# A change to a kernel

A Trainium2 kernel in raw Bass. Each change is traced through the code before it is run; then its result is given, and at the end why.

## The inputs

From the reference program:

~~~python
kernel_name = 'mk_seq_postln_d1_jaxref_r4_ce4fcf'
_drawn_inputs = setup_inputs
def setup_inputs(seed: int=0):
    np.random.seed(seed)
    _w = jnp.asarray
    def _L0_attn_setup():
        import jax, jax.numpy as jnp
        import numpy as np
        B, N, D = (2, 512, 256)
        H, FD, HD = (16, 16, 64)
        ENC = 128
        EPS = 1e-12
        RD = 4.0
        RRD = 2.0
        R2 = float(np.sqrt(2.0))
        def taylor_exp(x):
            x2 = (x[..., :, None] * x[..., None, :]).reshape(*x.shape[:-1], FD * FD) / R2
            return jnp.concatenate([jnp.ones_like(x[..., :1]), x / RRD, x2 / RD], axis=-1)
        key = jax.random.key(seed)
        ks = jax.random.split(key, 7)
        s = 1.0 / np.sqrt(D)
        x = jax.random.normal(ks[0], (B, N, D), dtype=jnp.float32)
        Wq = jax.random.normal(ks[1], (H * FD, D), dtype=jnp.float32) * s
        Wk = jax.random.normal(ks[2], (H * FD, D), dtype=jnp.float32) * s
        Wv = jax.random.normal(ks[3], (H * HD, D), dtype=jnp.float32) * s
        Wk_enc = jax.random.normal(ks[4], (H * FD, D), dtype=jnp.float32) * s
        Wv_enc = jax.random.normal(ks[5], (H * HD, D), dtype=jnp.float32) * s
        Wout = jax.random.normal(ks[6], (D, H * HD), dtype=jnp.float32) * s
        return {'x': x, 'Wq': Wq, 'Wk': Wk, 'Wv': Wv, 'Wk_enc': Wk_enc, 'Wv_enc': Wv_enc, 'Wout': Wout}
    _L0_attn_in = _L0_attn_setup()
    def _L0_ffn_setup():
        import jax, jax.numpy as jnp
        import numpy as np
        E, H, I = (8, 256, 1024)
        B, S = (4, 512)
        key = jax.random.key(seed)
        k0, k1, k2, k3 = jax.random.split(key, 4)
        s = 0.02
        return {'hidden_states': jax.random.normal(k0, (B, S, H), dtype=jnp.float32), 'w1': jax.random.normal(k1, (E, H, I), dtype=jnp.float32) * s, 'b1': jnp.zeros((E, I), dtype=jnp.float32), 'w2': jax.random.normal(k2, (E, I, H), dtype=jnp.float32) * s, 'b2': jnp.zeros((E, H), dtype=jnp.float32), 'wr': jax.random.normal(k3, (H, E), dtype=jnp.float32) * s, 'br': jnp.zeros((E,), dtype=jnp.float32)}
    _L0_ffn_in = _L0_ffn_setup()
    _d = {'L0_attn_x': _L0_attn_in['x'], 'L0_attn_Wq': _L0_attn_in['Wq'], 'L0_attn_Wk': _L0_attn_in['Wk'], 'L0_attn_Wv': _L0_attn_in['Wv'], 'L0_attn_Wk_enc': _L0_attn_in['Wk_enc'], 'L0_attn_Wv_enc': _L0_attn_in['Wv_enc'], 'L0_attn_Wout': _L0_attn_in['Wout'], 'L0_ffn_w1': _L0_ffn_in['w1'], 'L0_ffn_b1': _L0_ffn_in['b1'], 'L0_ffn_w2': _L0_ffn_in['w2'], 'L0_ffn_b2': _L0_ffn_in['b2'], 'L0_ffn_wr': _L0_ffn_in['wr'], 'L0_ffn_br': _L0_ffn_in['br']}
    _x0 = _d['L0_attn_x']
    _d['L0_attn_x'] = jax.random.normal(jax.random.fold_in(jax.random.key(seed), 1), (8, 512, 256), dtype=_x0.dtype)
    del _x0
    return _d
def setup_inputs(seed=0):
    import zlib
    import numpy as np
    out = dict(_drawn_inputs(seed))
    spreads = {'L0_ffn_b1': (0.0, 0.409), 'L0_ffn_b2': (0.0, 0.1), 'L0_ffn_br': (0.0, 0.1)}
    factors = {}
    for name, (base, spread) in spreads.items():
        noise = np.random.default_rng([zlib.crc32(name.encode()), seed]).standard_normal(out[name].shape)
        drawn = base * np.exp(spread * noise) if base else spread * noise
        out[name] = jnp.asarray(drawn.astype(out[name].dtype))
    for name, factor in factors.items():
        out[name] = (out[name] * factor).astype(out[name].dtype)
    return out
~~~

## The kernel

This version passes the check below. Parts that the changes do not touch are left out, as marked.

~~~python
from contextlib import ExitStack
import numpy as np
import concourse.bass as bass
from concourse import mybir
F32 = mybir.dt.float32
F32R = mybir.dt.float32r
BF16 = mybir.dt.bfloat16
I32 = mybir.dt.int32
ALU = mybir.AluOpType
ACT = mybir.ActivationFunctionType
AX = mybir.AxisListType
P = 128
B, N, D = 8, 512, 256
H, FD, HD = 16, 16, 64
NT = N // P
KD = D // P
PAIRS = H // 2
PM = 4
NK = N + P
E, I = 8, 1024
TOK = B * N
TT = TOK // P
IC = I // P
SLOTS = TT + E - 1
CQ = float(1.0 / (4.0 * np.sqrt(2.0)))
HALF_ROOT = float(np.sqrt(0.5))
EPS_Z, EPS_LN = 1e-12, 1e-5
SKIP = 2 * TOK
UNITS, GAPS, WIDTH = 4, 32, 1792
UNIT_BLOCKS = [[(NT, 0, 0)], [(0, 0, 0)], [(3, 384, 0), (1, 128, 128)], [(2, 256, 0)]]
UNIT_AT, UNIT_COLS = [0, 512, 1024, 1536], [512, 512, 512, 256]
FIXED, FIXES = [1, 3, 5, 7], 7
RING, ATT, INV = 4, 12, 4
V_LATE_AT = {0: 0, 2: 1, 4: 2, 5: 3, 6: 4}
QK_AT = {10: 0, 12: 1, 14: 2, 16: 3, 18: 4}
OUT_AT = {15: 0, 20: 1, 21: 2, 22: 3}
V_EARLY_AT = {23: 0, 24: 1, 25: 2, 26: 3, 27: 4}
TURN_AT, ROUTER_AT = {28: 0, 29: 1}, 30
XH_GAP, XL_GAP = 7, 8
INVERT_GAP, NORM_GAP, MOMENTS_GAP, CENTRE_GAP, RSTD_GAP = 1, 6, 24, 26, 25
COPY_UNIT, DEN_UNIT = 3, 2
QH = N // 2
def piece_numbers():
    order = []
    for b in range(B):
        for g in range(GAPS):
            if g in V_LATE_AT:
                order.append((b, "v", NT + 1 + V_LATE_AT[g]))
            if g in QK_AT and b + 1 < B:
                order.append((b + 1, "qk", QK_AT[g]))
            if g in OUT_AT and b > 0:
                order.append((b - 1, "out", OUT_AT[g]))
            if g in V_EARLY_AT and b + 1 < B:
                order.append((b + 1, "v", V_EARLY_AT[g]))
            if g in TURN_AT and b > 0:
                order.append((b - 1, "turn", TURN_AT[g]))
            if g == ROUTER_AT and b > 0:
                order.append((b - 1, "router", 0))
    order += [(B - 1, "turn", k) for k in range(2)] + [(B - 1, "router", 0)]
    return {key: n for n, key in enumerate(order)}
PIECE_NO = piece_numbers()
def attention_and_experts(nc, xT_in, x_in, wqk_in, wv_in, wo_in, w1_in, b1_in, w2_in, b2_in, wr_in, br_in, out):
    ybuf = nc.dram_tensor("attention_rows", [TOK + 1, D], F32).ap()
    inv_rows = nc.dram_tensor("inv_rows", [H, N], F32).ap()
    k_rows = nc.dram_tensor("k_rows", [2, H, 4, FD, NK], F32).ap()
    q_rows = nc.dram_tensor("q_rows", [2, H, 4, FD, N], F32).ap()
    with ExitStack() as ctx:
        def sem(name):
            return ctx.enter_context(nc.semaphore(name))
        logits = ctx.enter_context(nc.sbuf_tensor("logits", [P, TT, E], F32))
        ident = ctx.enter_context(nc.sbuf_tensor("ident", [P, P], F32))
        tables = (
            ctx.enter_context(nc.sbuf_tensor("falling", [P, E], F32)),
            ctx.enter_context(nc.sbuf_tensor("tile_starts", [P, TT], F32)),
            ctx.enter_context(nc.sbuf_tensor("count128", [P, P], F32)),
            ctx.enter_context(nc.sbuf_tensor("before", [P, P], BF16)),
            ctx.enter_context(nc.sbuf_tensor("ones", [P, P], BF16)),
            ctx.enter_context(nc.sbuf_tensor("ones32", [P, TT], F32)),
# ... lines 79 to 82 left out
def attention(nc, sem, xT_in, x_in, wqk_in, wv_in, wo_in, wr_in, br_in, ybuf, inv_rows, k_rows, q_rows,
              logits, ident, tables):
    falling, tile_starts, count128, before, ones, ones32 = tables
    with ExitStack() as ctx:
        def sb(name, shape, dt=F32):
            return ctx.enter_context(nc.sbuf_tensor(name, shape, dt))
        def ps(name, shape):
            return ctx.enter_context(nc.psum_tensor(name, shape, F32))
# ... lines 91 to 98 left out
        kh, kl = sb("kh", [P, 2, NK], F32R), sb("kl", [P, 2, NK], F32R)
        qop = sb("qop", [P, RING, N], F32R)
        kop = sb("kop", [P, RING, NK], F32R)
        values = sb("values", [P, NT + 1, I])
        w = sb("w", [P, 2, 2, WIDTH])
        wsum = sb("wsum", [P, 2, 2, N])
        att = sb("att", [P, ATT, N])
        den_sb = sb("den_sb", [P, QH])
        inv = sb("inv", [P, INV, N])
        y = sb("y", [P, NT, D])
        yT = sb("yT", [P, NT * KD, P])
        mask = sb("mask", [P, 2 * P])
        onehot = sb("onehot", [P, 63])
        of_pair = sb("of_pair", [P, PAIRS])
        of_group = sb("of_group", [P, 2, P])
        stats = sb("stats", [P, NT, 6])
        mv = sb("mv", [P, NT, 2])
        eps, minus_half = sb("y_eps", [P, 1]), sb("y_minus_half", [P, 1])
        rstd = sb("rstd", [P, NT])
        zrow = den_sb[0:1, :]
        slot = [ps("slot0", [P, 2, N]), ps("slot1", [P, 2, N])]
        osum = [ps("osum0", [P, N]), ps("osum1", [P, N])]
        den = ps("den", [P, N])
        piece = ps("piece", [P, N])
        w_loaded = [sem(f"w_loaded{i}") for i in range(7)]
        small_loaded = sem("small_loaded")
        w_split = sem("w_split")
        consts, zeroed, filled, router_made = sem("consts"), sem("zeroed"), sem("filled"), sem("router_tables")
        xT_loaded, y_loaded = sem("xT_loaded"), sem("y_loaded")
        x_split = sem("x_split")
        kq_sent = sem("kq_sent")
        op_ready = [sem(f"op_ready{i}") for i in range(RING // 2)]
        scored, squared, w_ready, wsummed = sem("scored"), sem("squared"), sem("w_ready"), sem("wsummed")
        weighed, att_copied = sem("weighed"), sem("att_copied")
        den_full, den_copied = sem("den_full"), sem("den_copied")
        inverted, inv_out = sem("inverted"), sem("inv_out")
        inv_loaded = [sem(f"inv_loaded{i}") for i in range(INV // 2)]
        normalised = sem("normalised")
        piece_full, piece_read = sem("piece_full"), sem("piece_read")
        qk_hi = sem("qk_hi")
        first_full, first_low, first_copied = sem("first_full"), sem("first_low"), sem("first_copied")
        paired, picked, spread, out_full, out_read = (sem(n) for n in ("paired", "picked", "spread", "out_full",
                                                                       "out_read"))
        y_step, rstd_step, y_ready = sem("y_step"), sem("rstd_step"), sem("y_ready")
        y_stored = sem("y_stored")
        STEPS = 2 * NT
        first_bank = [slot[0][:, 0, :], slot[0][:, 1, :], slot[1][:, 0, :], slot[1][:, 1, :], osum[0][:, :],
                      osum[1][:, :], den[:, :], piece[:, :], osum[0][:, :], osum[1][:, :]]
        spread_bank = [den, osum[0]]
        def staged(n):
            return att[:, 8 + n, :] if n < 3 else att[:, 2 * (n - 3):2 * (n - 3) + 2, :]
        def out_bank(t):
            return slot[t // 2][:, t % 2, 0:D]
        def nth(b, kind, i):
            return PIECE_NO[b, kind, i]
        block = ctx.enter_context(nc.Block())
        @block.sync
        def _(sp):
            def load_x(b):
                if b > 0:
                    sp.wait_ge(x_split, 2 * b)
                sp.dma_start(xT[:, :, :], xT_in[b]).then_inc(xT_loaded, 16)
            def load_rows(b):
                if b > 0:
                    sp.wait_ge(y_stored, 16 * b)
                    sp.wait_ge(piece_full, nth(b - 1, "turn", 1) + 1)
                sp.dma_start(y[:, :, :], x_in[b]).then_inc(y_loaded, 16)
            def send(b, m):
                if b >= 2:
                    for r in range(RING // 2):
                        sp.wait_ge(op_ready[r], 64 * (b - 1))
                heads = slice(8 * m, 8 * m + 8)
                def low_made(i):
                    if b == 0:
                        sp.wait_ge(first_low, i + 1)
                    else:
                        sp.wait_ge(piece_read, nth(b, "qk", i) + 1)
                sp.wait_ge(qk_hi, 5 * b + 3 * m + 1)
# ... lines 177 to 187 left out
            def gather(b, g):
                n = b * PAIRS // 2 + g
                sp.wait_ge(kq_sent, 128 * (2 * b + g // 2 + 1))
                if n >= RING // 2:
                    sp.wait_ge(scored, UNITS * 2 * (n - RING // 2 + 1))
                at, heads = n * 2 % RING, slice(4 * g, 4 * g + 4)
                sp.dma_start(kop[:, at:at + 2, :].bitcast(F32),
                             k_rows[b % 2, heads].rearrange("(p s) c i n -> (s c i) p n", p=2))\
                    .then_inc(op_ready[n % 2], 16)
                sp.dma_start(qop[:, at:at + 2, :].bitcast(F32),
                             q_rows[b % 2, heads].rearrange("(p s) c i n -> (s c i) p n", p=2))\
                    .then_inc(op_ready[n % 2], 16)
            def store_inverse(b):
                sp.wait_ge(inverted, b + 1)
                if b > 0:
                    for i in range(len(inv_loaded)):
                        sp.wait_ge(inv_loaded[i], 32 * b * PAIRS // (2 * len(inv_loaded)))
                for s in range(2):
                    for c in range(2):
                        at = 32 * (2 * s + c)
                        sp.dma_start(inv_rows[PAIRS * s:PAIRS * s + PAIRS, QH * c:QH * c + QH],
                                     den_sb[at:at + PAIRS, :]).then_inc(inv_out, 16)
            def load_inverse(b, g):
                n = b * PAIRS // 2 + g
                if n >= INV // 2:
                    sp.wait_ge(normalised, 2 * (n - INV // 2 + 1))
                at = 2 * n % INV
                sp.wait_ge(inv_out, 64 * (b + 1))
                for s in range(2):
                    rows = inv_rows[PAIRS * s + 2 * g:PAIRS * s + 2 * g + 2, :]
                    sp.dma_start(inv[HD * s:HD * s + HD, at:at + 2, :],
                                 rows.partition_broadcast(HD)).then_inc(inv_loaded[n % (INV // 2)], 16)
            def store_rows(b):
                sp.wait_ge(y_ready, NT * (b + 1))
                sp.dma_start(ybuf[1:TOK + 1, :].rearrange("(b t p) d -> b p t d", p=P, t=NT)[b],
                             y[:, :, :]).then_inc(y_stored, 16)
            load_x(0)
            for n in range(7):
                src = wqk_in[:, n, :] if n < 3 else wv_in[:, n - 3, :]
                sp.dma_start(staged(n), src).then_inc(w_loaded[n], 16)
            for m in range(2):
# ... lines 229 to 259 left out
        def _(pool):
# ... lines 261 to 268 left out
            pool.affine_select(out=ident[:, :], in_=ident[:, :], compare_op=ALU.not_equal, fill=1.0, base=0,
                               pattern=[[-1, P]], channel_multiplier=1).then_inc(consts, 1)
            pool.affine_select(out=mask[:, :].rearrange("p (b c) -> p b c", b=2),
                               in_=mask[:, :].rearrange("p (b c) -> p b c", b=2), compare_op=ALU.is_ge, fill=0.0,
                               base=0, pattern=[[0, 2], [1, P]], channel_multiplier=-1).then_inc(consts, 1)
            pool.memset(onehot[:, 31:32], 1.0).then_inc(consts, 1)
            groups = of_group[:, :, :].rearrange("p c (s n) -> p c s n", s=2)
            pool.affine_select(out=groups, in_=groups, compare_op=ALU.is_ge, fill=0.0, base=0,
                               pattern=[[-32, 2], [-64, 2], [0, HD]], channel_multiplier=1).then_inc(consts, 1)
            pool.wait_ge(consts, 4)
            pool.affine_select(out=groups, in_=groups, compare_op=ALU.is_ge, fill=0.0, base=31,
                               pattern=[[32, 2], [64, 2], [0, HD]], channel_multiplier=-1).then_inc(consts, 1)
            pool.iota(falling[:, :], [[-1, E]], base=E, channel_multiplier=0,
                      allow_small_or_imprecise_dtypes=True).then_inc(router_made, 1)
            pool.iota(tile_starts[:, :], [[P, TT]], base=0, channel_multiplier=0,
                      allow_small_or_imprecise_dtypes=True).then_inc(router_made, 1)
            pool.iota(count128[:, :], [[1, P]], base=0, channel_multiplier=0,
                      allow_small_or_imprecise_dtypes=True).then_inc(router_made, 1)
            pool.memset(ones32[:, :], 1.0).then_inc(router_made, 1)
            pool.memset(ones[:, :], 1.0).then_inc(router_made, 1)
            pool.memset(before[:, :], 1.0).then_inc(router_made, 1)
            pool.wait_ge(router_made, 6)
            pool.affine_select(out=before[:, :], in_=before[:, :], compare_op=ALU.is_gt, fill=0.0, base=0,
                               pattern=[[1, P]], channel_multiplier=-1).then_inc(router_made, 1)
            def add_blocks(n, u):
                src, dst = w[:, n % 2, :, :], wsum[:, n % 2, :, :]
                pool.wait_ge(w_ready, FIXES * n + FIXED[u])
                if u == 1:
                    if n >= 2:
                        pool.wait_ge(den_full, n - 1)
                    pool.tensor_tensor(dst, src[:, :, 0:N], src[:, :, N:2 * N], ALU.add).then_inc(wsummed, 1)
                elif u == 2:
                    pool.wait_ge(wsummed, 4 * n + 1)
                    pool.tensor_tensor(dst[:, :, P:N], dst[:, :, P:N], src[:, :, 2 * N + P:3 * N],
                                       ALU.add).then_inc(wsummed, 1)
                    pool.wait_ge(wsummed, 4 * n + 2)
                    pool.tensor_tensor(dst[:, :, 3 * P:N], dst[:, :, 3 * P:N], src[:, :, 2 * N:2 * N + P],
                                       ALU.add).then_inc(wsummed, 1)
                else:
                    pool.wait_ge(wsummed, 4 * n + 3)
                    pool.tensor_tensor(dst[:, :, 2 * P:N], dst[:, :, 2 * P:N], src[:, :, 3 * N:WIDTH],
                                       ALU.add).then_inc(wsummed, 1)
            def deviation(b):
                pool.wait_ge(y_step, STEPS * (b + 1))
                pool.tensor_tensor(rstd[:, :], mv[:, :, 1], eps[:, :].to_broadcast([P, NT]),
                                   ALU.add).then_inc(rstd_step, 1)
                pool.wait_ge(rstd_step, 2 * b + 1)
                pool.tensor_tensor(rstd[:, :], rstd[:, :], minus_half[:, :].to_broadcast([P, NT]),
                                   ALU.pow).then_inc(rstd_step, 1)
            for u in range(1, UNITS):
                add_blocks(0, u)
            for b in range(B):
                for g in range(GAPS):
                    n, u = b * PAIRS + g // UNITS + 1, g % UNITS
                    if n < B * PAIRS and u > 0:
                        add_blocks(n, u)
                    if b > 0 and g == RSTD_GAP:
                        deviation(b - 1)
            deviation(B - 1)
        @block.scalar
        def _(act):
            def square(n, u):
                at, cols = UNIT_AT[u], UNIT_COLS[u]
                act.wait_ge(scored, UNITS * n + u + 1)
                if n >= 2:
                    act.wait_ge(weighed, UNITS * (n - 2) + u + 1)
                    act.wait_ge(wsummed, 4 * (n - 1))
                act.activation(w[:, n % 2, :, at:at + cols], slot[u % 2][:, :, 0:cols], ACT.Square,
                               bias=HALF_ROOT).then_inc(squared, 1)
            def copy_first(t):
                act.wait_ge(first_full, 5 + t + 1)
                act.activation(values[:, t, 0:512], first_bank[5 + t], ACT.Copy).then_inc(first_copied, 1)
            def copy_values(b, c, t):
                act.wait_ge(piece_full, nth(b, "v", 5 * c + t) + 1)
                act.activation(values[:, t, 512 * c:512 * c + 512], piece[:, :], ACT.Copy).then_inc(piece_read, 1)
            def high_qk(b, i):
                if b == 0:
                    act.wait_ge(first_full, i + 1)
                else:
                    act.wait_ge(piece_full, nth(b, "qk", i) + 1)
                if i == 0 and b > 0:
                    act.wait_ge(kq_sent, 256 * b)
                dst = (qh[:, 0, :], kh[:, 0, 0:N], kh[:, :, N:NK], qh[:, 1, :], kh[:, 1, 0:N])[i]
                bank = first_bank[i] if b == 0 else piece[:, :]
                src = bank[:, 0:2 * P].rearrange("p (m n) -> p m n", m=2) if i == 2 else bank
                act.activation(dst, src, ACT.Copy, scale=CQ if i in (0, 3) else 1.0).then_inc(qk_hi, 1)
            def copy_att(n):
                act.wait_ge(weighed, UNITS * (n + 1))
                if n == 0:
                    act.wait_ge(w_split, 22)
                if n >= ATT:
                    act.wait_ge(piece_full, nth((n - ATT) // PAIRS, "out", NT - 1) + 1)
                act.activation(att[:, n % ATT, :], osum[n % 2][:, :], ACT.Copy).then_inc(att_copied, 1)
            def copy_den(b):
                act.wait_ge(den_full, PAIRS * (b + 1))
                if b > 0:
                    act.wait_ge(inv_out, 64 * b)
                else:
                    act.wait_ge(small_loaded, 64)
                act.activation(den_sb[:, :], den[:, 0:QH], ACT.Identity, bias=EPS_Z).then_inc(den_copied, 1)
            act.wait_ge(xT_loaded, 16)
            act.activation(xh[:, :, :], xT[:, :, :], ACT.Copy).then_inc(x_split, 1)
            for i in range(5):
                high_qk(0, i)
            for t in range(NT + 1):
                copy_first(t)
            for u in range(UNITS):
                square(0, u)
            for b in range(B):
                for g in range(GAPS):
                    p, u = g // UNITS, g % UNITS
                    if g - 1 in V_LATE_AT:
                        copy_values(b, 1, V_LATE_AT[g - 1])
                    if b + 1 < B and g - 1 in QK_AT:
                        high_qk(b + 1, QK_AT[g - 1])
                    if b + 1 < B and g - 1 in V_EARLY_AT:
                        copy_values(b + 1, 0, V_EARLY_AT[g - 1])
                    if b * PAIRS + p + 1 < B * PAIRS:
                        square(b * PAIRS + p + 1, u)
                    if u == COPY_UNIT and b * PAIRS + p > 0:
                        copy_att(b * PAIRS + p - 1)
                copy_den(b)
            copy_att(B * PAIRS - 1)
        @block.vector
        def _(dve):
            def split_qk(n):
                hi, lo = (t[:, n, :, :].rearrange("p k n -> p (k n)") for t in (wqk_h, wqk_l))
                dve.wait_ge(w_loaded[n], 16)
                dve.tensor_copy(hi, staged(n)).then_inc(w_split, 1)
                dve.wait_ge(w_split, 2 * n + 1)
                dve.tensor_tensor(lo, staged(n), hi.bitcast(F32), ALU.subtract).then_inc(w_split, 1)
            def split_v(c, n):
                hi, lo = (t[:, n // 2, n % 2, 512 * c:512 * c + 512] for t in (wv_h, wv_l))
                src = staged(3 + n)[:, c, :]
                dve.wait_ge(w_loaded[3 + n], 16)
                dve.tensor_copy(hi, src).then_inc(w_split, 1)
                dve.wait_ge(w_split, 6 + 2 * (4 * c + n) + 1)
                dve.tensor_tensor(lo, src, hi.bitcast(F32), ALU.subtract).then_inc(w_split, 1)
            def split_x_high(b):
                dve.wait_ge(xT_loaded, 16 * (b + 1))
                dve.wait_ge(piece_full, nth(b - 1, "v", 9) + 1)
                dve.tensor_copy(xh[:, :, :], xT[:, :, :]).then_inc(x_split, 1)
            def split_x_low(b):
                dve.wait_ge(x_split, 2 * b + 1)
                dve.tensor_tensor(xl[:, :, :], xT[:, :, :], xh[:, :, :].bitcast(F32), ALU.subtract).then_inc(x_split, 1)
            def low_qk(b, i):
                dve.wait_ge(qk_hi, 5 * b + i + 1)
                hi = (qh[:, 0, :], kh[:, 0, 0:N], kh[:, :, N:NK], qh[:, 1, :], kh[:, 1, 0:N])[i]
                dst = (ql[:, 0, :], kl[:, 0, 0:N], kl[:, :, N:NK], ql[:, 1, :], kl[:, 1, 0:N])[i]
                bank = first_bank[i] if b == 0 else piece[:, :]
                src = bank[:, 0:2 * P].rearrange("p (m n) -> p m n", m=2) if i == 2 else bank
                dve.scalar_tensor_tensor(dst, src, CQ if i in (0, 3) else 1.0, hi.bitcast(F32), ALU.mult,
                                         ALU.subtract).then_inc(first_low if b == 0 else piece_read, 1)
            def finish_weights(n, u):
                src = w[:, n % 2, :, UNIT_AT[u]:UNIT_AT[u] + UNIT_COLS[u]]
                cut = (0, P, 2 * P, P)[u]
                dve.wait_ge(squared, UNITS * n + u + 1)
                if cut:
                    dve.scalar_tensor_tensor(src[:, :, 0:cut], src[:, :, 0:cut], 0.5,
                                             mask[:, 0:cut].unsqueeze(1).to_broadcast([P, 2, cut]), ALU.add,
                                             ALU.mult).then_inc(w_ready, 1)
                dve.tensor_scalar(src[:, :, cut:], src[:, :, cut:], 0.5, None, ALU.add).then_inc(w_ready, 1)
            def invert(b):
                dve.wait_ge(den_copied, b + 1)
                dve.reciprocal(den_sb[:, :], den_sb[:, :]).then_inc(inverted, 1)
            def normalise(n):
                dve.wait_ge(inv_loaded[n // 2 % (INV // 2)], 32 * (n // INV + 1))
                dve.wait_ge(att_copied, n + 1)
                dve.tensor_tensor(att[:, n % ATT, :], att[:, n % ATT, :], inv[:, n % INV, :],
                                  ALU.mult).then_inc(normalised, 1)
            def pick(p):
                if p == 0:
                    dve.wait_ge(inverted, B)
                    dve.wait_ge(paired, 1)
                dve.tensor_scalar(inv[:, p // 2, QH * (p % 2):QH * (p % 2) + QH], den_sb[:, :], of_pair[:, p:p + 1],
                                  None, ALU.mult).then_inc(picked, 1)
            def normalise_last(p):
                n = (B - 1) * PAIRS + p
                dve.wait_ge(spread, p + 1)
                dve.wait_ge(att_copied, n + 1)
                dve.tensor_tensor(att[:, n % ATT, :], att[:, n % ATT, :], spread_bank[p % 2][:, :],
                                  ALU.mult).then_inc(normalised, 1)
            def residual_last(t):
                dve.wait_ge(out_full, t + 1)
                if t == 0:
                    dve.wait_ge(y_loaded, 16 * B)
                dve.tensor_tensor(y[:, t, :], out_bank(t), y[:, t, :], ALU.add).then_inc(out_read, 1)
                dve.wait_ge(out_read, t + 1)
                dve.bn_stats(stats[:, t, :], y[:, t, :]).then_inc(y_step, 1)
            def residual(b, t):
                dve.wait_ge(piece_full, nth(b, "out", t) + 1)
                dve.wait_ge(y_loaded, 16 * (b + 1))
                dve.tensor_tensor(y[:, t, :], piece[:, 0:D], y[:, t, :], ALU.add).then_inc(piece_read, 1)
                dve.wait_ge(piece_read, nth(b, "out", t) + 1)
                dve.bn_stats(stats[:, t, :], y[:, t, :]).then_inc(y_step, 1)
            def moments(b):
                dve.wait_ge(y_step, STEPS * b + NT)
                for t in range(NT):
                    dve.bn_aggr(mv[:, t, :], stats[:, t, :]).then_inc(y_step, 1)
            def centre(b):
                dve.wait_ge(rstd_step, 2 * b + 2)
                for t in range(NT):
                    dve.tensor_scalar(y[:, t, :], y[:, t, :], mv[:, t, 0:1], rstd[:, t:t + 1], ALU.subtract,
                                      ALU.mult).then_inc(y_ready, 1)
            def copy_turned(b, k):
                dve.wait_ge(piece_full, nth(b, "turn", k) + 1)
                bank = osum[1] if b == B - 1 and k == 1 else piece
                dve.tensor_copy(yT[:, 4 * k:4 * k + 4, :],
                                bank[:, :].rearrange("p (t n) -> p t n", n=P)).then_inc(piece_read, 1)
            def logits_of(b):
                dve.wait_ge(piece_full, nth(b, "router", 0) + 1)
                dve.tensor_tensor(logits[:, bass.ts(b, NT), :], piece[:, 0:NT * E].rearrange("p (t e) -> p t e", e=E),
                                  br[:, :].unsqueeze(1).to_broadcast([P, NT, E]), ALU.add).then_inc(piece_read, 1)
            dve.wait_ge(xT_loaded, 16)
            split_x_low(0)
            for n in range(3):
                split_qk(n)
            for i in range(3):
                low_qk(0, i)
            split_v(0, 0)
            low_qk(0, 3)
            split_v(0, 1)
            low_qk(0, 4)
            split_v(0, 2)
            split_v(0, 3)
            for n in range(4):
                split_v(1, n)
            dve.wait_ge(consts, 5)
            dve.tensor_reduce(of_pair[:, :], ident[:, :].rearrange("p (g q) -> p q g", g=4)[:, 0:PAIRS, :], AX.X,
                              ALU.add).then_inc(paired, 1)
            for u in range(UNITS):
                finish_weights(0, u)
            dve.wait_ge(small_loaded, 64)
            for b in range(B):
                for g in range(GAPS):
                    n, u = b * PAIRS + g // UNITS + 1, g % UNITS
                    if b + 1 < B and g - 1 in QK_AT:
                        low_qk(b + 1, QK_AT[g - 1])
                    if b > 0 and g - 1 in OUT_AT:
                        residual(b - 1, OUT_AT[g - 1])
                    if b > 0 and g - 1 in TURN_AT:
                        copy_turned(b - 1, TURN_AT[g - 1])
                    if b > 0 and g - 1 == ROUTER_AT:
                        logits_of(b - 1)
                    if n < B * PAIRS:
                        finish_weights(n, u)
                    if b + 1 < B and g == XH_GAP:
                        split_x_high(b + 1)
                    if b + 1 < B and g == XL_GAP:
                        split_x_low(b + 1)
                    if b > 0 and g == INVERT_GAP:
                        invert(b - 1)
                    if b > 0 and 0 <= g - NORM_GAP < PAIRS:
                        normalise((b - 1) * PAIRS + g - NORM_GAP)
                    if b > 0 and g == MOMENTS_GAP:
                        moments(b - 1)
                    if b > 0 and g == CENTRE_GAP:
                        centre(b - 1)
            invert(B - 1)
            pick(0)
            pick(1)
            for p in range(PAIRS):
                if p + 2 < PAIRS:
                    pick(p + 2)
                normalise_last(p)
            for t in range(NT):
                residual_last(t)
            moments(B - 1)
            centre(B - 1)
            copy_turned(B - 1, 0)
            copy_turned(B - 1, 1)
            logits_of(B - 1)
        @block.tensor
        def _(pe):
            def three(dst, wh, wl, vh, vl):
                parts = [(wh, vh), (wh, vl), (wl, vh)]
                for n, (a, k) in enumerate((a, k) for a in range(3) for k in range(KD)):
                    last = pe.matmul(dst, parts[a][0](k), parts[a][1](k), start=(n == 0), stop=(n == 3 * KD - 1),
                                     skip_group_check=True)
                return last
            def take_piece(b, kind, i):
                if nth(b, kind, i) > 0:
                    pe.wait_ge(piece_read, nth(b, kind, i))
            def project_qk(b, i):
                which, ms, cols = ((0, (0,), N), (1, (0,), N), (2, (0, 1), P), (0, (1,), N), (1, (1,), N))[i]
                if b > 0:
                    take_piece(b, "qk", i)
                if i == 0:
                    pe.wait_ge(x_split, 2 * (b + 1))
                if b == 0:
                    pe.wait_ge(w_split, 2 * (which + 1))
                bank = first_bank[i] if b == 0 else piece[:, :]
                for n, m in enumerate(ms):
                    last = three(bank[:, n * cols:(n + 1) * cols],
                                 lambda k: wqk_h[:, which, k, m * P:m * P + P],
                                 lambda k: wqk_l[:, which, k, m * P:m * P + P],
                                 lambda k: xh[:, k, 0:cols], lambda k: xl[:, k, 0:cols])
                last.then_inc(first_full if b == 0 else piece_full, 1)
            def project_values(b, c, t):
                enc = int(t == NT)
                a, cols = 0 if enc else t * P, slice(512 * c, 512 * c + 512)
                first = b == 0 and c == 0
                if not first:
# ... lines 572 to 576 left out
                if b == 0:
                    pe.wait_ge(w_split, (10, 14, 18, 22)[2 * c + enc])
                last = three(first_bank[5 + t] if first else piece[:, :], lambda k: xh[:, k, a:a + P], lambda k: xl[:, k, a:a + P],
                             lambda k: wv_h[:, enc, k, cols], lambda k: wv_l[:, enc, k, cols])
                last.then_inc(first_full if first else piece_full, 1)
            def output(b, t):
                take_piece(b, "out", t)
                if t == 0:
                    pe.wait_ge(normalised, PAIRS * (b + 1))
                    if b == 0:
                        pe.wait_ge(small_loaded, 64)
                for p in range(PAIRS):
                    last = pe.matmul(piece[:, 0:D], att[:, (b * PAIRS + p) % ATT, t * P:t * P + P], wo[:, p, :],
                                     start=(p == 0), stop=(p == PAIRS - 1))
                last.then_inc(piece_full, 1)
            def spread_inverse(p):
                pe.wait_ge(picked, p + 1)
                if p == 0:
                    pe.wait_ge(att_copied, (B - 1) * PAIRS + PAIRS - 1)
                if p >= 2:
                    pe.wait_ge(normalised, (B - 1) * PAIRS + p - 1)
                for c in range(2):
                    last = pe.matmul(spread_bank[p % 2][:, QH * c:QH * c + QH], of_group[:, c, :],
                                     inv[:, p // 2, QH * (p % 2):QH * (p % 2) + QH], start=True, stop=True)
                last.then_inc(spread, 1)
            def output_last(p):
                n = (B - 1) * PAIRS + p
                pe.wait_ge(normalised, n + 1)
                if p == 0:
                    pe.wait_ge(squared, UNITS * PAIRS * B)
                for t in range(NT):
                    last = pe.matmul(out_bank(t), att[:, n % ATT, t * P:t * P + P], wo[:, p, :], start=(p == 0),
                                     stop=(p == PAIRS - 1), skip_group_check=True)
                    if p == PAIRS - 1:
                        last.then_inc(out_full, 1)
            def turn_rows(b, k):
                bank = osum[1] if b == B - 1 and k == 1 else piece
                if bank is piece:
                    take_piece(b, "turn", k)
                else:
                    pe.wait_ge(att_copied, B * PAIRS)
                if k == 0:
                    pe.wait_ge(y_ready, NT * (b + 1))
                for n in range(4):
                    t, c = 2 * k + n // KD, n % KD
                    last = pe.transpose(bank[:, n * P:n * P + P], y[:, t, c * P:c * P + P], ident[:, :])
                last.then_inc(piece_full, 1)
            def router(b):
                take_piece(b, "router", 0)
                for t in range(NT):
                    for k in range(KD):
                        last = pe.matmul(piece[:, t * E:(t + 1) * E], yT[:, t * KD + k, :], wr[:, k, :],
                                         start=(k == 0), stop=(k == KD - 1), skip_group_check=True)
                last.then_inc(piece_full, 1)
            def scores(n, u):
                if u == 0:
                    pe.wait_ge(op_ready[n // 2 % 2], 32 * (n // RING + 1))
                if n == 0 and u < 2:
                    pe.wait_ge(first_low, 2 * u + 2)
                if UNITS * n + u >= 2:
                    pe.wait_ge(squared, UNITS * n + u - 1)
                for j, q0, col in UNIT_BLOCKS[u]:
                    for s in range(2):
                        last = pe.matmul(slot[u % 2][:, s, col:col + N - q0],
                                         kop[HD * s:HD * s + HD, n % RING, j * P:j * P + P],
                                         qop[HD * s:HD * s + HD, n % RING, q0:N], start=True, stop=True,
                                         skip_group_check=True)
                last.then_inc(scored, 1)
            def weigh(n, u):
                p = n % PAIRS
                pe.wait_ge(w_ready, FIXES * n + FIXED[u])
                if u == 0 and n >= 2:
                    pe.wait_ge(att_copied, n - 1)
                if u == 0 and n == 0:
                    pe.wait_ge(first_copied, 5)
                elif u == 0 and p % 4 == 0:
                    pe.wait_ge(piece_read, nth(n // PAIRS, "v", 9 if p else 4) + 1)
                for j, q0, col in UNIT_BLOCKS[u]:
                    for s in range(2):
                        h, at = 2 * p + s, UNIT_AT[u] + col
                        last = pe.matmul(osum[n % 2][HD * s:HD * s + HD, q0:N], values[:, j, h * HD:h * HD + HD],
                                         w[:, n % 2, s, at:at + N - q0], start=(u == 0), stop=(u == UNITS - 1),
                                         skip_group_check=True)
                last.then_inc(weighed, 1)
            def denominators(n):
                b, p = n // PAIRS, n % PAIRS
                pe.wait_ge(wsummed, 4 * n + 4)
                if p == 0 and b > 0:
                    pe.wait_ge(den_copied, b)
                for s in range(2):
                    for c in range(2):
                        at = 32 * (2 * s + c)
                        last = pe.matmul(den[at:at + 32, 0:QH], onehot[:, 31 - p:63 - p],
                                         wsum[:, n % 2, s, QH * c:QH * c + QH], start=(p == 0),
                                         stop=(p == PAIRS - 1), tile_position=(0, at), skip_group_check=True)
                last.then_inc(den_full, 1)
            for i in range(5):
                project_qk(0, i)
            for t in range(NT + 1):
                project_values(0, 0, t)
            pe.wait_ge(consts, 5)
            for u in range(UNITS):
                scores(0, u)
            for b in range(B):
                for g in range(GAPS):
                    n, u = b * PAIRS + g // UNITS, g % UNITS
                    if n + 1 < B * PAIRS:
                        scores(n + 1, u)
                    weigh(n, u)
                    if u == DEN_UNIT:
                        denominators(n)
                    if g in V_LATE_AT:
                        project_values(b, 1, V_LATE_AT[g])
                    if b + 1 < B and g in QK_AT:
                        project_qk(b + 1, QK_AT[g])
                    if b > 0 and g in OUT_AT:
                        output(b - 1, OUT_AT[g])
                    if b + 1 < B and g in V_EARLY_AT:
                        project_values(b + 1, 0, V_EARLY_AT[g])
                    if b > 0 and g in TURN_AT:
                        turn_rows(b - 1, TURN_AT[g])
                    if b > 0 and g == ROUTER_AT:
                        router(b - 1)
            spread_inverse(0)
# ... lines 701 to 707 left out
def experts(nc, sem, w1_in, b1_in, w2_in, b2_in, ybuf, logits, ident, tables, out):
    with ExitStack() as ctx:
        def sb(name, shape, dt=F32):
            return ctx.enter_context(nc.sbuf_tensor(name, shape, dt))
        def ps(name, shape):
            return ctx.enter_context(nc.psum_tensor(name, shape, F32))
# ... lines 714 to 730 left out
EVEN = SLOTS + SLOTS % 2
CODED = 8
LOADED_EARLY = 2
def load_expert(sp, e, w1, w2, w1_in, w2_in, w_sem):
    sp.dma_start(w1[:, e, :, :], w1_in[:, e, :, :]).then_inc(w_sem[e % 2], 16)
    sp.dma_start(w2[:, e, :, :], w2_in[:, e, :, :]).then_inc(w_sem[e % 2], 16)
def route(nc, ctx, sem, w_seq, table_loaded, w_sem, routed, w1, w2, b1, b2, w1_in, w2_in, b1_in, b2_in,
          logits, tables, row_index, out_index, gates, expert_of):
    falling, tile_starts, count128, before, ones, ones32 = tables
    def sb(name, shape, dt=F32):
        return ctx.enter_context(nc.sbuf_tensor(name, shape, dt))
    def ps(name, shape):
        return ctx.enter_context(nc.psum_tensor(name, shape, F32))
# ... lines 744 to 782 left out
    def _(sp):
        sp.dma_start(b1[:, :], b1_in).then_inc(table_loaded, 16)
        sp.dma_start(b2[:, :], b2_in.partition_broadcast(P)).then_inc(table_loaded, 16)
        for e in range(LOADED_EARLY):
            load_expert(sp, e, w1, w2, w1_in, w2_in, w_sem)
        sp.wait_ge(table_loaded, 32)
    @block.gpsimd
    def _(pool):
        pool.iota(token1[:, :], [[P, TT]], base=1, channel_multiplier=1,
                  allow_small_or_imprecise_dtypes=True).then_inc(made, 1)
    @block.scalar
    def _(act):
        act.wait_ge(exp_in, 1)
        act.activation(gate[:, :], second[:, :], ACT.Exp).then_inc(exp_out, 1)
    @block.tensor
    def _(pe):
        pe.wait_ge(counted, 1)
        flat = hot[:, :, :].rearrange("p t e -> p (t e)")
        pe.matmul(ranks[:, :], before[:, :], flat, start=True, stop=True)
        pe.matmul(totals[:, :], ones[:, :], flat, start=True, stop=True).then_inc(counted, 1)
        for t in range(TT):
            if t % (TT // CODED) == 0:
                pe.wait_ge(placed, t // (TT // CODED) + 1)
            last = pe.matmul(found[:, :], in_row[:, t, :], carried[:, t, :, :].rearrange("p a s -> p (a s)"),
                             start=(t == 0), stop=(t == TT - 1))
        last.then_inc(found_all, 1)
# ... lines 809 to 811 left out
        def after(op):
            n[0] += 1
            op.then_inc(step, 1)
            dve.wait_ge(step, n[0])
        def over_e(ap):
            return ap.unsqueeze(2).to_broadcast([P, TT, E])
        def over_t(ap):
            return ap.unsqueeze(1).to_broadcast([P, TT, E])
# ... lines 820 to 884 left out
def run_experts(nc, ctx, sem, w_seq, w1, w2, b1, b2, row_index, out_index, gates, expert_of,
                ybuf, ident, out, w_sem, w1_in, w2_in):
    RING = 4
    UNROLL = 4
    PEELED = 3
    def sb(name, shape, dt=F32):
        return ctx.enter_context(nc.sbuf_tensor(name, shape, dt))
    def ps(name, shape):
        return ctx.enter_context(nc.psum_tensor(name, shape, F32))
    rows = sb("rows", [P, RING, D])
    rows_col = sb("rows_col", [P, RING], I32)
    out_col = sb("out_col", [P, 2], I32)
    rowsT = sb("rowsT", [P, 2, KD, P])
# ... lines 898 to 910 left out
    down = [ps("down0", [P, D]), ps("down1", [P, D])]
    gathered = [sem(f"gathered{i}") for i in range(RING)]
    indexed, ready_consts = sem("indexed"), sem("loop_consts")
    turned_full, rowsT_ready = sem("turned_full"), sem("rowsT_ready")
# ... lines 915 to 920 left out
    NORM = 4
    FINAL = 4
    def steps(eng, body):
        for s in range(PEELED):
            body(s, s)
        loops = (SLOTS - PEELED - 1) // UNROLL
        with eng.Fori(0, loops) as i:
            for j in range(UNROLL):
                body(i * UNROLL + (PEELED + j), PEELED + j)
        for s in range(PEELED + loops * UNROLL, SLOTS):
            body(s, s)
    def expert(eng, s):
        return eng.value_load(expert_of[0:1, bass.ds(s, 1)], min_val=0, max_val=E - 1)
    block = ctx.enter_context(nc.Block())
    @block.sync
    def _(sp):
        for e in range(LOADED_EARLY, E):
            load_expert(sp, e, w1, w2, w1_in, w2_in, w_sem)
            sp.wait_ge(w_sem[(e - 1) % 2], 32 * ((e - 1) // 2 + 1))
            if e - 1 == LOADED_EARLY - 1:
                sp.sem_inc(w_seq, LOADED_EARLY)
            else:
                sp.sem_inc(w_seq, 1)
        sp.wait_ge(w_sem[(E - 1) % 2], 32 * ((E - 1) // 2 + 1))
        sp.sem_inc(w_seq, 1)
    @block.gpsimd
    def _(pool):
# ... lines 948 to 950 left out
        def gather(s, k):
            pool.tensor_copy(rows_col[:, k % RING:k % RING + 1], row_index[:, bass.ds(s, 1)]).then_inc(indexed, 1)
            pool.wait_ge(indexed, s + 1)
            pool.sem_inc(passed, 1)
            pool.indirect_dma_start(rows[:, k % RING, :], None, ybuf[:, :],
                                    bass.IndirectOffsetOnAxis(ap=rows_col[:, k % RING:k % RING + 1], axis=0))\
                .then_inc(gathered[k % RING], 16)
        def finish(s, k):
            p = k % 2
# ... lines 960 to 989 left out
    def _(act):
        def turn(s, k):
            act.wait_ge(turned_full, s + 1)
            if not (isinstance(s, int) and s < 2):
                act.wait_ge(up_full, s - 1)
            act.activation(rowsT[:, k % 2, :, :], turned[:, :].rearrange("p (k n) -> p k n", k=KD),
                           ACT.Copy).then_inc(rowsT_ready, 1)
        def body(s, k):
            if not (isinstance(s, int) and s == SLOTS - 1):
                turn(s + 1, k + 1)
            e = expert(act, s)
            act.wait_ge(upT_full, s + 1)
            if not (isinstance(s, int) and s < 2):
                act.wait_ge(down_full, s - 1)
            for c in range(IC):
                act.activation(active[:, k % 2, c, :], upT[:, c * P:(c + 1) * P], ACT.Gelu,
                               bias=b1[:, bass.ds(e * IC + c, 1)]).then_inc(active_ready, 1)
        turn(0, 0)
        steps(act, body)
    @block.vector
    def _(dve):
        def residual(s, k):
            p = k % 2
            e = expert(dve, s)
            dve.wait_ge(down_full, s + 1)
            if not (isinstance(s, int) and s < 2):
                dve.wait_ge(final_step, s * FINAL - FINAL)
            dve.tensor_tensor(result[:, p, :], down[p][:, :], b2[:, bass.ds(e * D, D)], ALU.add).then_inc(down_read, 1)
            dve.wait_ge(down_read, s + 1)
            dve.scalar_tensor_tensor(result[:, p, :], result[:, p, :], gates[:, bass.ds(s, 1)], rows[:, k % RING, :],
                                     ALU.mult, ALU.add).then_inc(norm_step, 1)
            dve.wait_ge(norm_step, s * NORM + 1)
            dve.bn_stats(stats[:, p, :], result[:, p, :]).then_inc(norm_step, 1)
            dve.wait_ge(norm_step, s * NORM + 2)
            dve.sem_inc(dve_passed, 1)
            dve.bn_aggr(mv[:, p, :], stats[:, p, :]).then_inc(norm_step, 1)
            dve.wait_ge(norm_step, s * NORM + 3)
            dve.tensor_scalar(centred[:, p, :], result[:, p, :], mv[:, p, 0:1], None,
                              ALU.subtract).then_inc(norm_step, 1)
        def body(s, k):
            dve.wait_ge(up_full, s + 1)
            if not (isinstance(s, int) and s < 2):
                dve.wait_ge(upT_full, s - 1)
            dve.tensor_copy(inner[:, k % 2, :], up[:, :]).then_inc(inner_ready, 1)
            if not (isinstance(s, int) and s == 0):
                residual(s - 1, k - 1)
# ... lines 1036 to 1038 left out
    def _(pe):
        def turn(s, k):
            pe.wait_ge(gathered[k % RING], (s - k % RING) * (16 // RING) + 16)
            if not (isinstance(s, int) and s == 0):
                pe.wait_ge(rowsT_ready, s)
            for c in range(KD):
                last = pe.transpose(turned[:, c * P:(c + 1) * P], rows[:, k % RING, c * P:(c + 1) * P], ident[:, :])
            last.then_inc(turned_full, 1)
        def second(s, k):
            e = expert(pe, s)
            pe.wait_ge(active_ready, s * IC + IC)
            if not (isinstance(s, int) and s < 2):
                pe.wait_ge(down_read, s - 1)
            for c in range(IC):
                last = pe.matmul(down[k % 2][:, :], active[:, k % 2, c, :], w2[:, bass.ds(e, 1), c, :].rearrange(
                    "p o d -> p (o d)"), start=(c == 0), stop=(c == IC - 1))
            last.then_inc(down_full, 1)
# ... lines 1056 to 1080 left out
_OUT = (B, N, D)
def kernel(**inputs):
# ... lines 1083 to 1087 left out
    def by_row(w):
        return w.T.reshape(KD, P, w.shape[0]).transpose(1, 0, 2)
# ... lines 1090 to 1106 left out
    args = [nc.dram_tensor(k, v.shape, mybir.dt.from_np(v.dtype), kind="ExternalInput").ap() for k, v in arrays.items()]
    out = nc.dram_tensor("out", _OUT, F32, kind="ExternalOutput").ap()
# ... lines 1109 to 1112 left out
~~~

## The check

Each version is built for the chip and then run in the instruction-level simulator with its race detector on. The run must end, and the outputs must be finite and agree with the reference within bounds. A version can fail by a data race, a semaphore race, a deadlock, NaN or inf, wrong values, a read of memory that it has not written, or a refusal by the build. The simulator fills memory that was never written with NaN and refuses most reads of bytes that still belong to an earlier tile. The race detector takes semaphore waits and drains, with what follows from them, as order. Queue order serves between TensorE's matmuls and transposes, except in the row-tile case below; on another engine it does not order a compute instruction's write after an earlier compute instruction's read, whatever the distance. It also counts as data races, when nothing orders them, two engines on one PSUM bank and 32-partition quadrant, reads included; two matmuls from different row tiles of one tiling mode into one bank and quadrant; and two Pool instructions in which different Q7 cores both read or both write the same 16 partitions, the cores being counted from each operand's start partition. A wait on an engine's compute instruction covers its earlier compute instructions. Most reads of SBUF or PSUM bytes last written under another tensor's name are refused, padding included.

## Change 1, to the kernel above

~~~diff
--- before.py
+++ after.py
@@ -29,16 +29,16 @@
 UNITS, GAPS, WIDTH = 4, 32, 1792
 UNIT_BLOCKS = [[(NT, 0, 0)], [(0, 0, 0)], [(3, 384, 0), (1, 128, 128)], [(2, 256, 0)]]
 UNIT_AT, UNIT_COLS = [0, 512, 1024, 1536], [512, 512, 512, 256]
-FIXED, FIXES = [1, 3, 5, 7], 7
+FIXED, FIXES = [0, 2, 4, 6], 6
 RING, ATT, INV = 4, 12, 4
-V_LATE_AT = {0: 0, 2: 1, 4: 2, 5: 3, 6: 4}
-QK_AT = {10: 0, 12: 1, 14: 2, 16: 3, 18: 4}
-OUT_AT = {15: 0, 20: 1, 21: 2, 22: 3}
-V_EARLY_AT = {23: 0, 24: 1, 25: 2, 26: 3, 27: 4}
-TURN_AT, ROUTER_AT = {28: 0, 29: 1}, 30
-XH_GAP, XL_GAP = 7, 8
-INVERT_GAP, NORM_GAP, MOMENTS_GAP, CENTRE_GAP, RSTD_GAP = 1, 6, 24, 26, 25
-COPY_UNIT, DEN_UNIT = 3, 2
+V_LATE_AT = {0: 0, 1: 1, 2: 2, 3: 3, 4: 4}
+QK_AT = {9: 0, 11: 1, 13: 2, 15: 3, 17: 4}
+OUT_AT = {18: 0, 20: 1, 22: 2, 24: 3}
+V_EARLY_AT = {19: 0, 21: 1, 23: 2, 25: 3, 27: 4}
+TURN_AT, ROUTER_AT = {29: 0, 30: 1}, 31
+XH_GAP, XL_GAP = 6, 7
+INVERT_GAP, NORM_GAP, MOMENTS_GAP, CENTRE_GAP, RSTD_GAP = 1, 8, 25, 27, 26
+COPY_UNIT, DEN_UNIT = 0, 3
 QH = N // 2
 def piece_numbers():
     order = []
@@ -136,6 +136,7 @@
         normalised = sem("normalised")
         piece_full, piece_read = sem("piece_full"), sem("piece_read")
         qk_hi = sem("qk_hi")
+        enc_ready = sem("enc_ready")
         first_full, first_low, first_copied = sem("first_full"), sem("first_low"), sem("first_copied")
         paired, picked, spread, out_full, out_read = (sem(n) for n in ("paired", "picked", "spread", "out_full",
                                                                        "out_read"))
@@ -294,6 +295,7 @@
                 src, dst = w[:, n % 2, :, :], wsum[:, n % 2, :, :]
                 pool.wait_ge(w_ready, FIXES * n + FIXED[u])
                 if u == 1:
+                    pool.wait_ge(enc_ready, n + 1)
                     if n >= 2:
                         pool.wait_ge(den_full, n - 1)
                     pool.tensor_tensor(dst, src[:, :, 0:N], src[:, :, N:2 * N], ALU.add).then_inc(wsummed, 1)
@@ -335,6 +337,9 @@
                     act.wait_ge(wsummed, 4 * (n - 1))
                 act.activation(w[:, n % 2, :, at:at + cols], slot[u % 2][:, :, 0:cols], ACT.Square,
                                bias=HALF_ROOT).then_inc(squared, 1)
+            def add_half(n):
+                act.wait_ge(squared, UNITS * n + 1)
+                act.activation(w[:, n % 2, :, 0:N], w[:, n % 2, :, 0:N], ACT.Identity, bias=0.5).then_inc(enc_ready, 1)
             def copy_first(t):
                 act.wait_ge(first_full, 5 + t + 1)
                 act.activation(values[:, t, 0:512], first_bank[5 + t], ACT.Copy).then_inc(first_copied, 1)
@@ -374,6 +379,8 @@
                 copy_first(t)
             for u in range(UNITS):
                 square(0, u)
+                if u == 0:
+                    add_half(0)
             for b in range(B):
                 for g in range(GAPS):
                     p, u = g // UNITS, g % UNITS
@@ -385,6 +392,8 @@
                         copy_values(b + 1, 0, V_EARLY_AT[g - 1])
                     if b * PAIRS + p + 1 < B * PAIRS:
                         square(b * PAIRS + p + 1, u)
+                        if u == 0:
+                            add_half(b * PAIRS + p + 1)
                     if u == COPY_UNIT and b * PAIRS + p > 0:
                         copy_att(b * PAIRS + p - 1)
                 copy_den(b)
@@ -496,7 +505,7 @@
             dve.wait_ge(consts, 5)
             dve.tensor_reduce(of_pair[:, :], ident[:, :].rearrange("p (g q) -> p q g", g=4)[:, 0:PAIRS, :], AX.X,
                               ALU.add).then_inc(paired, 1)
-            for u in range(UNITS):
+            for u in range(1, UNITS):
                 finish_weights(0, u)
             dve.wait_ge(small_loaded, 64)
             for b in range(B):
@@ -508,9 +517,9 @@
                         residual(b - 1, OUT_AT[g - 1])
                     if b > 0 and g - 1 in TURN_AT:
                         copy_turned(b - 1, TURN_AT[g - 1])
-                    if b > 0 and g - 1 == ROUTER_AT:
-                        logits_of(b - 1)
-                    if n < B * PAIRS:
+                    if b > 1 and g == 0:
+                        logits_of(b - 2)
+                    if n < B * PAIRS and u > 0:
                         finish_weights(n, u)
                     if b + 1 < B and g == XH_GAP:
                         split_x_high(b + 1)
@@ -524,6 +533,7 @@
                         moments(b - 1)
                     if b > 0 and g == CENTRE_GAP:
                         centre(b - 1)
+            logits_of(B - 2)
             invert(B - 1)
             pick(0)
             pick(1)
@@ -644,7 +654,10 @@
                 last.then_inc(scored, 1)
             def weigh(n, u):
                 p = n % PAIRS
-                pe.wait_ge(w_ready, FIXES * n + FIXED[u])
+                if u == 0:
+                    pe.wait_ge(enc_ready, n + 1)
+                else:
+                    pe.wait_ge(w_ready, FIXES * n + FIXED[u])
                 if u == 0 and n >= 2:
                     pe.wait_ge(att_copied, n - 1)
                 if u == 0 and n == 0:
~~~

### Trace

1. The diff, hunk by hunk.
   - Constants: `FIXED, FIXES` become `[0, 2, 4, 6], 6`. The gap tables for projections, outputs, turns and router move, as do the x split, normalise, moments, centre and deviation gaps. `COPY_UNIT` goes from 3 to 0 and `DEN_UNIT` from 2 to 3.
   - A new semaphore `enc_ready`.
   - Pool `add_blocks`: at `u == 1` it also waits `enc_ready >= n + 1`.
   - ACT `add_half(n)`: in place on `w[:, n % 2, :, 0:N]`, called after `square(n, 0)`.
   - DVE: unit 0 leaves `finish_weights`. `logits_of` moves to gap 0 of the following batch, with one call after the loop for batch B-2.
   - PE `weigh`: unit 0 waits `enc_ready` in place of `w_ready`.

2. Do the `w_ready` counts agree? Units 1, 2 and 3 have `cut` 128, 256 and 128, each non-zero, so each gives two increments, six per n. After units 1, 2 and 3 the counts are 6n+2, 6n+4 and 6n+6, which are `FIXED[1..3]` with `FIXES = 6`. `FIXED[0]` is no longer used for an ordering by `weigh`. The counts agree.

3. Is `add_half` ordered with what it reads? It waits `squared >= 4n + 1`, the completion of `square(n, 0)`, whose increment is number 4n+1. So the same-engine read after write is closed. Its readers are `weigh(n, 0)` and `add_blocks(n, 1)`, and both wait `enc_ready >= n + 1`. The overwrite by `square(n + 2, 0)` waits `weighed >= 4n + 1` and `wsummed >= 4(n + 1)`, so both readers have finished. Identity with an immediate bias is already a form in `copy_den`; the Trainium skill's ScalarE page allows bias as an immediate. Unit 0 has no mask (`cut` 0), so +0.5 is the whole of the old step.

4. `weigh(0, 0)` writes `osum[0]`, which was `first_bank[4]`, read by DVE `low_qk(0, 4)`, and `first_bank[8]`. Did the removed `w_ready` wait order that DVE read? `project_values(0, 0, 3)` rewrites that bank earlier on PE. Its wait for the former reader is in left-out lines of `project_values`. The later `weigh` is behind that matmul on PE, and `first_copied >= 5` covers the ACT read. No new exposure appears in the printed lines.

5. Does the piece order still match? Within one batch the gaps are late values 0–4, qk 9, 11, 13, 15, 17, out 18, 20, 22, 24, early values 19, 21, 23, 25, 27, turns 29, 30 and router 31. No gap holds two pieces, and `piece_numbers` builds from the same tables. Router(b-1) is issued at gap 31 of batch b and read by DVE at gap 0 of batch b+1 as `logits_of((b+1) - 2)`; router(6) is read after the loop. Every piece has one reader. The numbering closes.

6. `denominators(n)` at u = 3 waits `wsummed >= 4n + 4`, made by Pool one pair earlier. `copy_den(b)` follows ACT's gap 31 and waits `den_full >= 8(b + 1)`, reached at PE gap 31. The next `denominators` with p = 0 is at gap 3 of the next batch and waits `den_copied`. That order has no cycle.

7. Moments: the last `residual(b - 1, 3)` is on DVE at gap 25 (OUT 24), ahead of `moments` in that gap. Pool's `deviation` is at gap 26, `centre` at 27, the first turn on PE at 29. Each step follows its source.

8. What of `COPY_UNIT = 0`? `copy_att(b * PAIRS + p - 1)` now runs on ACT at the first gap of pair p, after `square(n + 1, 0)` and `add_half(n + 1)`. For n >= 12 it contains
   `act.wait_ge(piece_full, nth((n - ATT) // PAIRS, "out", NT - 1) + 1)`.
   In batch 0 and up to n = 11 (batch 1, gap 16) that wait is absent. In batch 1, gap 20 has p = 5, u = 0, so the call is `copy_att(12)`. It waits for `out` of batch 0, tile 3, because slot 12 % 12 = 0 still holds pair 0 of batch 0.

9. When does PE make that piece? `OUT_AT` now places tile 3 at gap 24, so `output(0, 3)` is issued in PE gap 24 of batch 1. Before the change the copy was at gap 23 and tile 3 at gap 22. Can PE get to gap 24 while ACT stands in gap 20? ACT has by then issued `square(14, 0)`, `add_half(14)` and `copy_values(2, 0, 0)` (early value of gap 19). `square(14, 1)` is behind the blocked copy.

10. Follow PE.
   - Gap 20: `output(0, 1)` takes the piece after that ACT copy, which precedes the block; it goes.
   - Gap 21: `scores(14, 1)` waits `squared >= 56`, met. `project_values(2, 0, 1)` waits for DVE's `residual(0, 1)`. DVE at gap 21 does that residual before `finish_weights(14, 1)`, so it goes.
   - Gap 22: `scores(14, 2)` needs `squared >= 57`, met by the 57 squares through `(14, 0)`. Then `output(0, 2)` calls `take_piece`, which needs the early value of gap 21 read. That read is ACT's `copy_values(2, 0, 1)` at ACT gap 22, behind the blocked `copy_att(12)`. PE stops.

11. Even without that piece wait, gap 23's `scores(14, 3)` needs `squared >= 58`, that is `square(14, 1)`, which is also behind the copy. So there are two separate ways round the cycle: ACT waits for PE gap 24, and PE waits at gap 22 for ACT gap 22. No other engine supplies either increment: the `v` reads and the squares are ACT's only. Reordering is not available, since the ScalarE queue is strict FIFO in the Trainium skill's PSUM page, and a blocked wait holds what follows it on ACT.

12. Other places. DVE also stalls, at gap 21 in `finish_weights(14, 1)` on `squared >= 58`; that is a consequence. Sync's loop is partly left out, and the verdict does not need it. Nothing printed shows a race or bad value before batch 1, gap 20.

13. The circular wait is certain on every schedule: `copy_att(12)` in batch 1 needs `output(0, 3)`, and PE cannot pass `output(0, 2)` without ACT moving on. The new weight path itself closes through `enc_ready`. The forecast is a deadlock in the second batch.

Verdict before the run: it deadlocks (chance of passing: 3 in 100).

### Result

The version deadlocked.

~~~text
DeadlockException: Deadlock detected!
simulate(): machine quiescent with 45 timeline(s) still parked — deadlock:
  core 0 I-1791: parked on SemWait { wait: SyncWait { sync_type: semaphore, id: 132, ant_name: Some("piece_full"), wait_mode: sem_ge_imm, wait_value: Some(32), wait_reg: None }, receive_overhead_ns: 8 }
  core 0 I-200: parked on SemWait { wait: SyncWait { sync_type: semaphore, id: 146, ant_name: Some("y_ready"), wait_mode: sem_ge_imm, wait_value: Some(4), wait_reg: None }, receive_overhead_ns: 0 }
  core 0 I-3288: parked on SemWait { wait: SyncWait { sync_type: semaphore, id: 120, ant_name: Some("squared"), wait_mode: sem_ge_imm, wait_value: Some(58), wait_reg: None }, receive_overhead_ns: 7 }
  core 0 I-5086: parked on SemWait { wait: SyncWait { sync_type: semaphore, id: 133, ant_name: Some("piece_read"), wait_mode: sem_ge_imm, wait_value: Some(29), wait_reg: None }, receive_overhead_ns: 29 }
[cut]
~~~

## Trying a fix

Steps 8 to 11 found it. `piece_full` 32 is `copy_att(12)` awaiting `output(0, 3)`; `piece_read` 29 is PE at `output(0, 2)`; `squared` 58 is DVE's `finish_weights(14, 1)`; `y_ready` 4 is `store_rows(0)`. The list is cut. With `COPY_UNIT` 0, tile 3 must be issued by gap 20, behind no ACT read after that copy.

~~~diff
--- before.py
+++ after.py
@@ -34,6 +34,6 @@
 V_LATE_AT = {0: 0, 1: 1, 2: 2, 3: 3, 4: 4}
 QK_AT = {9: 0, 11: 1, 13: 2, 15: 3, 17: 4}
-OUT_AT = {18: 0, 20: 1, 22: 2, 24: 3}
-V_EARLY_AT = {19: 0, 21: 1, 23: 2, 25: 3, 27: 4}
+OUT_AT = {16: 0, 18: 1, 19: 2, 20: 3}
+V_EARLY_AT = {21: 0, 22: 1, 23: 2, 25: 3, 27: 4}
 TURN_AT, ROUTER_AT = {29: 0, 30: 1}, 31
 XH_GAP, XL_GAP = 6, 7
~~~

PE issues tile 3 in gap 20 after `weigh(13, 0)`, which needs only `copy_att(11)` from gap 16. Its piece is freed by DVE's `residual(0, 2)`, ahead of the stall, so ACT proceeds. The last `normalise` is at gap 15, before the first output, and no gap holds two pieces, so the numbering closes. Early values still start after pairs 0 to 3 are weighed. Left-out sync order and an unseen race beyond batch 1 are the remaining risks. Chance of passing: 82 in 100.

The patched version passed the check.

The pass confirms the cure; it was not run on a chip. Two lines, `OUT_AT` and `V_EARLY_AT`, changed together, so neither is proven alone. The alternation of outputs with early values is given up; `COPY_UNIT` 0 stays. "must be issued by gap 20" is too strict: with tile 2 at 20, tile 3 could stand at gap 21. "needs only `copy_att(11)`" is false: `weigh(13, 0)` also waits `enc_ready` 14.

## Why change 1 failed

The deciding rule comes from the code and the skill pages: ScalarE's queue is strict FIFO, and a set of semaphore waits that cannot be satisfied hangs a kernel. A slot's reuse wait is therefore safe only if its reader can be reached without the waiting copy or the work behind it. Before the change the copy stood at gap 23 and tile 3 at gap 22. A chip would hang too (not run).

The trace in hindsight. The verdict was right. Steps 8 to 10 decided it; gap 20, gap 24 and the absence of the wait up to n = 11 recount correctly.

Step 11's "two separate ways round the cycle" undercounts: there are at least three. The shortest was missed: at gap 24 `weigh(14, 0)` precedes `output(0, 3)` and waits `att_copied` 13, which `copy_att(12)` itself supplies. Putting the copy back at gap 23 alone would have left that circle.

Step 5's "Every piece has one reader" is false: later batches' qk pieces have two, `high_qk` on ACT and `low_qk` on DVE, though one `piece_read` increment.

Steps 4 and 10 (gap 21) lean on left-out waits of `project_values`; the gap 22 wait is printed.

To carry over. When a change moves a ring-slot copy earlier or the slot's last reader later, compute the first trip whose reuse wait names that reader, and check that the reader's engine can reach it without the copy itself or anything queued behind it.
